# A change to a kernel

A Trainium2 kernel in raw Bass. Each change is traced through the code before it is run; then its result is given, and at the end why.

## The kernel

This version passes the check below. Parts that the changes do not touch are left out, as marked.

~~~python
from contextlib import ExitStack
import concourse.bass as bass
from concourse import mybir
ALU = mybir.AluOpType
ACT = mybir.ActivationFunctionType
AX_X = mybir.AxisListType.X
F32 = mybir.dt.float32
F32R = mybir.dt.float32r
BF16 = mybir.dt.bfloat16
I32 = mybir.dt.int32
U32 = mybir.dt.uint32
P = 128
Q = 32
NQ = P // Q
FT = 256
# ... lines 16 to 19 left out
def ssm_moe_layer(nc, x, W_x, b_x, W_g, b_g, conv_w, conv_b, A_raw, B_ssm, C_ssm, W_dt, b_dt,
                  W_out, b_out, ln_g, ln_b, W1, b1, W2, b2, out):
    B, L, D = x.shape
    H, S = A_raw.shape
    E, _, DFF = W1.shape
    assert D == P and H % P == 0 and DFF % P == 0 and L % P == 0
    NTOK = B * L
    NT = NTOK // P
# ... lines 28 to 31 left out
    CH = 512
    NCH = NTOK // CH
    TPC = CH // P
    NG = P // NQ
# ... lines 36 to 42 stand in the diff
    XT8 = NT // 8
    GB = 4
    NGATE = B // GB
    FH = FT // P
# ... lines 47 to 49 left out
    with ExitStack() as ctx:
        def sb(name, shape, dt=F32):
            return ctx.enter_context(nc.sbuf_tensor(name, shape, dt))
        def sem(name):
            return ctx.enter_context(nc.semaphore(name))
        xs_dram = nc.dram_tensor("sorted_tokens", [ROWS, D], F32).ap()
        ys_dram = nc.dram_tensor("sorted_outputs", [ROWS, D], F32).ap()
        xn_dram = nc.dram_tensor("normalised_tokens", [NTOK, D], F32).ap()
        RA = sb("RA", [P, NTOK])
        RB = sb("RB", [P, HB, NTOK])
        RC = sb("RC", [P, HB, NTOK])
        XN = RA[:, :].rearrange("p (t d) -> p t d", d=D)
        UT = [RA[:, :].rearrange("p (g c) -> p g c", g=NG), RC[:, 0, :].rearrange("p (g c) -> p g c", g=NG)]
        YT = [RC[:, 1, :], RA[:, :]]
        INTRA = RB[:, 0, 0:NTOK // 2].rearrange("p (g m) -> p g m", m=2 * Q)
        NGRP = HB * NG
        INJ = RB[:, 1, 0:NGRP * NQ * S].rearrange("p (g m) -> p g m", m=NQ * S)
        READ = RB[:, 1, NGRP * NQ * S:NGRP * NQ * S + NPAIR * P].rearrange("p (r m) -> p r m", m=P)
        RR = sb("RR", [P, 7 * CH], F32R)
        NSLOT = 4
# ... lines 70 to 83 stand in the diff
        eb = [AR[:, (4 + s) * CH:(5 + s) * CH] for s in range(2)]
        junk = AR[:, 6 * CH:7 * CH]
        W2S = [AR[:, s * DFF:(s + 1) * DFF].rearrange("p (k d) -> p k d", k=KB) for s in range(3)]
        RAWX = sb("RAWX", [P, DFF])
        W1RAW = [AR[:, 3 * CH:4 * CH], AR[:, 9 * CH:10 * CH], AR[:, 10 * CH:11 * CH], RAWX[:, :]]
        def raw_slot(k):
            return k + 1 if k < 2 else 0 if k % 2 == 0 else 3
# ... lines 91 to 98 stand in the diff
        VC = sb("VC", [P, 8 + E * KB])
        bx, bg, bdt, cb = (VC[:, 2 * n:2 * n + 2] for n in range(4))
# ... lines 101 to 104 left out
        WoT = sb("WoT", [P, HB, D])
        b2s = sb("b2s", [P, 3, D])
        b2p = sb("b2p", [P, D])
        lng = sb("lng", [P, D])
        lnb = sb("lnb", [P, D])
        bo = sb("bo", [P, D])
        bor = sb("bor", [P, D])
        bop = sb("bop", [P, D], BF16)
# ... lines 113 to 147 left out
        def carve(region, n, dt=F32):
# ... lines 149 to 171 left out
        EX = carve(RC1, NS2).rearrange("p (b s j) -> p b s j", b=HB, s=S)
        ER = carve(RC1, HB * S * Q).rearrange("p (b s j) -> p b s j", b=HB, s=S)
# ... lines 174 to 188 left out
        VV = [batch(RB[:, 1, o4:], k) for o4 in (0, 2 * TH, TH, 3 * TH) for k in range(2)]
        assert NB8 == 8 and NG * P == NTOK // 2 and NG * NQ * S == NTOK // 4 and PPB * P == NTOK // 4
        PS = ctx.enter_context(nc.psum_tensor("PS", [P, 8, 512], F32))
        ps = [PS[:, n, :] for n in range(8)]
# ... lines 193 to 214 left out
        s_step = sem("pool_steps")
        s_step2 = sem("sync_steps")
# ... lines 217 to 243 left out
        s_needr = sem("blocks_needed_in_a_row")
# ... lines 245 to 252 left out
        s_ue = [sem(f"u_stored_{hb}") for hb in range(HB)]
# ... lines 254 to 259 left out
        s_earg = sem("exponents_ready")
        s_eexp = sem("decays_ready")
# ... lines 262 to 267 left out
        s_xs = sem("sorted_tile_loaded")
        s_tt = sem("sorted_tile_transposed")
        s_xtr = sem("sorted_tile_in_place")
        s_xlo = sem("sorted_tile_low_ready")
        s_m1 = [sem(f"expert_{n}_hidden") for n in "ab"]
        s_re = [sem(f"expert_{n}_relu") for n in "ab"]
# ... lines 274 to 276 left out
        s_yst = sem("expert_output_stored")
# ... lines 278 to 290 left out
        s_fo = sem("output_ready")
        s_out = sem("output_stored")
# ... lines 293 to 299 stand in the diff
        XSR = ROWS // P
        NZ = -(-XSR // ZR)
        YR = (ROWS - NTOK) // P
        NY = -(-YR // ZR)
        small = [(vrows[0:2, :], b_x.rearrange("(b p) -> b p", p=P)), (vrows[2:4, :], b_g.rearrange("(b p) -> b p", p=P)),
# ... lines 305 to 309 left out
                 (Cssm[:, :, :], C_ssm.rearrange("(b p) s -> p b s", p=P)),
                 (lng[:, :], ln_g.rearrange("(o d) -> o d", o=1).broadcast_to([P, D])),
# ... lines 312 to 317 stand in the diff
            eng.wait_ge(s_bnd, 1)
            return [0, *nc.values_load_multi_w_load_instructions(tsi[0:1, :], engines=(eng.engine,), min_val=1, max_val=MAXT)[1]]
# ... lines 320 to 326 stand in the diff
                sp.dma_start(dst, src, allow_slow_non_contiguous=True).then_inc(s_small, 16)
            sp.wait_ge(s_zero, 1)
            for n in range(NZ):
                w = min(ZR, XSR - n * ZR) * D
                sp.dma_start(xs_z[:, n * ZR * D:n * ZR * D + w], ZERO[:, 0:w]).then_inc(s_fill, 16)
            for n in range(NY):
                w = min(ZR, YR - n * ZR) * D
                sp.dma_start(ys_dram[NTOK:ROWS, :].rearrange("(p r) d -> p (r d)", p=P)[:, n * ZR * D:n * ZR * D + w],
# ... lines 335 to 345 left out
            def load_w2(k):
                sp.dma_start(W2S[k % 3], W2[k % E].rearrange("(k p) d -> p k d", p=P)).then_inc(s_w2[k % 3], 16)
                sp.dma_start(b2s[:, k % 3, :], b2[k % E:k % E + 1, :].broadcast_to([P, D])).then_inc(s_w2[k % 3], 16)
            for c in range(6):
# ... lines 350 to 372 stand in the diff
            load_w1(2)
            load_w1(3)
            load_w2(2)
            for g in range(E):
                if 1 <= g < E - 1:
                    sp.wait_ge(s_m2, bounds[g])
                    load_w2(g + 2)
                if 1 <= g <= E - 3:
                    if g == 1:
                        sp.wait_ge(s_ws, 3)
                    else:
# ... lines 384 to 406 stand in the diff
            sp.wait_ge(s_yps, PPB)
            sp.wait_ge(s_xnd, 16 * NCH)
# ... lines 409 to 428 left out
        def _(pool):
# ... lines 430 to 434 left out
            nc.gpsimd.memset(identity[:, :], 0.0).then_inc(s_const, 1)
# ... lines 436 to 452 left out
            for q in range(QT):
                pool.wait_ge(s_nmr, q + 1)
                for t in range(PIECES[q], PIECES[q + 1] - NACT[q]):
                    ins = nc.gpsimd.tensor_scalar(XN[:, t, :], XN[:, t, :], mean[:, t:t + 1], rstd[:, t:t + 1],
                                                  ALU.subtract, ALU.mult)
                ins.then_inc(s_nrm, 1)
                if q == QT - 2:
                    pool.wait_ge(s_wr, 2)
                    pool.wait_ge(s_wh, 2)
                    nc.gpsimd.tensor_tensor(PW[:, 1, :, :].rearrange("p j m -> p (j m)"), WT,
                                            PW[:, 0, :, :].rearrange("p j m -> p (j m)").bitcast(F32), ALU.subtract).then_inc(s_wl, 1)
# ... lines 464 to 467 left out
            for t in range(NT + NSLOT):
                if t >= NSLOT:
                    pool.wait_ge(s_scat[t % NSLOT], 16 * (t // NSLOT))
                    pool.sem_inc(s_ready, 1)
                if t < NT:
                    nc.gpsimd.indirect_dma_start(out=xs_dram, in_=XN[:, t, :], in_offset=None,
                                                 out_offset=bass.IndirectOffsetOnAxis(ap=posi[:, t:t + 1], axis=0)
# ... lines 475 to 481 stand in the diff
                pool.wait_ge(s_w2[g % 3], 32 * (g // 3 + 1))
                pool.wait_ge(s_w2[(g + 1) % 3], 32 * ((g + 1) // 3 + 1))
                if g >= 1:
                    pool.wait_ge(s_yad, bounds[g])
                nc.gpsimd.tensor_tensor(b2p[:, :], b2s[:, g % 3, :], b2s[:, (g + 1) % 3, :], ALU.add).then_inc(s_b2, 1)
                pool.wait_ge(s_b2, 3 * g + 1)
                nc.gpsimd.tensor_scalar(b2p[:, :], b2p[:, :], 0.5, 0.0, ALU.mult, ALU.add).then_inc(s_b2, 1)
                pool.wait_ge(s_b2, 3 * g + 2)
                pool.wait_ge(s_small, 16 * NSMALL)
                nc.gpsimd.tensor_tensor(b2p[:, :], b2p[:, :], lnb[:, :], ALU.add).then_inc(s_b2, 1)
                pool.wait_ge(s_b2, 3 * g + 3)
                if 1 <= g < E - 1:
                    k = g + 2
                    pool.wait_ge(s_wph, k - 2)
                    nc.gpsimd.tensor_tensor(W1l[k % 3], W1RAW[raw_slot(k)], W1h[k % 3].bitcast(F32), ALU.subtract
                                            ).then_inc(s_wps, 1)
# ... lines 498 to 510 stand in the diff
                if n >= NAR:
                    pool.wait_ge(s_xb, n - NAR + 1)
                for t in range(TB8):
                    nc.gpsimd.indirect_dma_start(out=GA[n][:, t, :], out_offset=None, in_=ys_dram,
                                                 in_offset=bass.IndirectOffsetOnAxis(
# ... lines 516 to 523 left out
        def _(act):
            act.sem_inc(s_ysb, 1)
            nc.scalar.preload_act_table_set("natural_log_exp_and_others")
# ... lines 527 to 530 left out
            def quarter(q):
# ... lines 532 to 535 left out
                nc.scalar.activation(rstd[:, c], lt[5][:, c], ACT.Exp, scale=-0.5).then_inc(s_lny, 1)
            def high(s, i):
# ... lines 538 to 540 left out
                nc.scalar.activation(xh[s], ps[s], ACT.Copy, accum_out=sumx[:, bass.ds(i * 2 + s, 1)]).then_inc(s_hi[s], 1)
# ... lines 542 to 550 left out
            def weights():
                act.wait_ge(s_wt, 4 * HB)
                PWH = PW[:, 0, :, :].rearrange("p j m -> p (j m)")
                for b, n in ((0, 4 * P), (1, 2 * P)):
                    w = slice(b * 4 * P, b * 4 * P + n)
                    nc.scalar.activation(WT[:, w], ps[b][:, 0:n], ACT.Copy).then_inc(s_wr, 1)
                    nc.scalar.activation(PWH[:, w], ps[b][:, 0:n], ACT.Copy).then_inc(s_wh, 1)
                nc.scalar.activation(WoT[:, :, :].rearrange("p b d -> p (b d)"), ps[3][:, 2 * P:4 * P], ACT.Copy).then_inc(s_wo, 1)
            for q in range(QT):
                quarter(q)
                if q == QT - 1:
                    act.wait_ge(s_vt, 1)
                    nc.scalar.activation(VC[:, :], ps[2][:, 0:8 + E * KB], ACT.Copy).then_inc(s_vc, 1)
# ... lines 564 to 571 left out
            def softplus(c, blocks=range(HB)):
                for hb in blocks:
                    act.wait_ge(s_min[hb], c + 1)
                    nc.scalar.activation(eb[hb], mb[hb], ACT.Exp).then_inc(s_exp[hb], 1)
# ... lines 576 to 585 left out
            nc.scalar.activation(sv[:, :, :], sv[:, :, :], ACT.Exp).then_inc(s_asq, 1)
            act.wait_ge(s_asq, 1)
            nc.scalar.activation(sv[:, :, :], sv[:, :, :], ACT.Ln, bias=1.0).then_inc(s_asq, 1)
            bounds = expert_bounds(act)
            with act.Fori(1, NCH // 2 - 1) as i:
# ... lines 591 to 594 left out
            high(1, NCH // 2 - 1)
            gate_input(NCH - 3)
            softplus(NCH - 2)
            gate_input(NCH - 2)
            def high_weights(k):
                act.wait_ge(s_w1[raw_slot(k)], 16)
# ... lines 601 to 608 stand in the diff
            softplus(NCH - 1, [1])
            nc.scalar.preload_act_table_set("sigmoid_and_others")
            NPIECE = HB * NGATE
            RCF = RC[:, :, :].rearrange("p b t -> p (b t)")
            def gate_piece(n):
                z = RCF[:, bass.ds(n * (GB * L), GB * L)]
                nc.scalar.activation(z, z, ACT.Sigmoid, scale=-1.0).then_inc(s_sig, 1)
# ... lines 616 to 623 stand in the diff
            for g in range(E):
                if g == 2:
# ... lines 626 to 636 stand in the diff
                    act.wait_ge(s_w1[raw_slot(k)], 16 * raw_loads(k))
                    nc.scalar.activation(W1h[k % 3], W1RAW[raw_slot(k)], ACT.Copy).then_inc(s_wph, 1)
                with act.Fori(bounds[g], bounds[g + 1]) as i:
                    for n in range(2):
                        e = (g + n) % E
                        for k in range(KB):
                            if k % 2 == 0:
                                act.wait_ge(s_m1[n], i * KB + (k + 2))
                            nc.scalar.activation(HID[n][:, k, :], ps[2 * n + k // 2][:, (k % 2) * FT:(k % 2 + 1) * FT],
                                                 ACT.Relu, bias=B1C[:, e, k:k + 1]).then_inc(s_re[n], 1)
                    place_tile(i + 1)
# ... lines 648 to 660 stand in the diff
                for k in range(2):
                    r = 2 * q + k
                    nc.scalar.activation(D0[q % 2][:, k * BC:(k + 1) * BC], cmask[:, :], ACT.Identity,
                                         scale=A32[:, r:r + 1]).then_inc(s_d0, 1)
# ... lines 665 to 667 left out
            for r in range(NPAIR):
# ... lines 669 to 672 left out
                nc.scalar.activation(UT[hb][:, 2 * rp:2 * rp + 2, :],
                                     PS[:, 2 + 2 * (r % 3):4 + 2 * (r % 3), 0:BC], ACT.Copy).then_inc(s_yev, 1)
# ... lines 675 to 683 left out
            for g in range(NT // 4):
# ... lines 685 to 692 left out
                if g + 1 in CUT:
# ... lines 694 to 696 left out
                    nc.scalar.activation(f[2], f[0], ACT.Ln, scale=1.0 / D, bias=epst).then_inc(s_actl, 1)
                    act.wait_ge(s_actl, k + 1)
                    nc.scalar.activation(f[3], f[2], ACT.Exp, scale=-0.5).then_inc(s_fy, 1)
            scale_groups(NF - 1)
        @block.vector
        def _(dve):
# ... lines 703 to 731 left out
            def statistics(q):
# ... lines 733 to 747 left out
                V.scalar_tensor_tensor(lt[1][:, c], lt[3][:, c], 1.0 / D, lt[2][:, c], ALU.mult, ALU.add).then_inc(s_lnv, 1)
# ... lines 749 to 779 left out
            def low(s, i):
                dve.wait_ge(s_hi[s], i + 1)
                V.tensor_tensor(xl[s], ps[s], xh[s].bitcast(F32), ALU.subtract).then_inc(s_lo[s], 1)
# ... lines 783 to 790 left out
            V.tensor_tensor(PA, ps[6], PI, ALU.add).then_inc(s_rkd, 1)
# ... lines 792 to 796 left out
            link(V.scalar_tensor_tensor(pad, ts9[:, 0:E], float(FT), e9[:, 0:E], ALU.mult, ALU.subtract))
            PA3 = PA.rearrange("p (e t) -> p e t", e=E)
            link(V.tensor_tensor(PA3, pad.rearrange("p (e o) -> p e o", o=1).broadcast_to([P, E, NT]), PA3, ALU.add))
# ... lines 800 to 803 left out
            def clamp(c, hb):
                dve.wait_ge(s_pr[0][hb], c + 1)
                if not isinstance(c, int) or c:
                    dve.wait_ge(s_exp[hb], c)
                V.scalar_tensor_tensor(mb[hb], ps[2 + hb], bdt[:, hb:hb + 1], softc.broadcast_to([P, CH]), ALU.add, ALU.min,
                                       accum_out=acc2[:, hb, bass.ds(c, 1)]).then_inc(s_min[hb], 1)
            def split_low(k):
                dve.wait_ge(s_wsh, k + 1)
# ... lines 812 to 818 stand in the diff
                if not last and not (isinstance(c, int) and c == 0):
                    low(1 - s, i + s)
                if last:
                    dve.wait_ge(s_hi[0], NCH // 2)
                    dve.wait_ge(s_hi[1], NCH // 2)
# ... lines 824 to 827 left out
                if last:
                    dve.wait_ge(s_sumv, 1)
                    V.scalar_tensor_tensor(bdtm[:, :], bdt, float(NTOK), ps[1][:, 0:HB], ALU.mult, ALU.add
                                           ).then_inc(s_sumr, 1)
                for hb in range(HB):
                    dve.wait_ge(s_pr[1][hb], c + 1)
                    V.tensor_tensor(RB[:, hb, bass.ds(c * CH, CH)], ps[4 + hb], bx[:, hb:hb + 1].broadcast_to([P, CH]),
                                    ALU.add).then_inc(s_ue[hb], 1)
# ... lines 836 to 847 left out
            link(V.scalar_tensor_tensor(qf, pad, -1.0, tile256.broadcast_to([P, E]), ALU.mult, ALU.add))
# ... lines 849 to 854 left out
            link(V.scalar_tensor_tensor(cnt[:, 1:2], cnt[:, 0:1], blk[:, 1:2], ONE[:, 0:1], ALU.subtract, ALU.add))
            V.scalar_tensor_tensor(need[:, :], cnt[:, 1:2], 1.0, ONE[:, 0:1], ALU.max, ALU.mult).then_inc(s_need, 1)
# ... lines 857 to 865 stand in the diff
                dve.wait_ge(s_ln[hb], NCH)
                dve.wait_ge(s_ue[hb], NCH)
# ... lines 868 to 870 left out
            link(V.tensor_tensor(dtv[:, :, 1], bdtm[:, :], dtv[:, :, 1], ALU.subtract))
            link(V.tensor_tensor(dtv[:, :, 0], dtv[:, :, 0], dtv[:, :, 1], ALU.add))
            link(V.tensor_scalar(dtv[:, :, 0], dtv[:, :, 0], 1.0 / NTOK, DT_MIN, ALU.mult, ALU.max))
# ... lines 874 to 883 left out
            for hb in range(HB):
                for n in range(NGATE):
# ... lines 886 to 889 left out
                    link(V.tensor_scalar(TG, u, cwn[:, hb, 1:2], cbn[:, hb:hb + 1], ALU.mult, ALU.add))
                    link(V.scalar_tensor_tensor(t3[:, :, 1:L], u3[:, :, 0:L - 1], cwn[:, hb, 0:1], t3[:, :, 1:L],
# ... lines 892 to 900 stand in the diff
                        dve.wait_ge(s_xt[0], NCH // 2)
                        dve.wait_ge(s_xt[1], NCH // 2)
                    w = GB * NC
                    link(V.transpose(UT[hb][:, :, n * w:(n + 1) * w].rearrange("p g c -> p c g"),
# ... lines 905 to 910 stand in the diff
                V.tensor_tensor(EX[:, hb], av[:, hb].broadcast_to([P, S, Q + 1]),
                                jv[:, :].rearrange("p (o j) -> p o j", o=1).broadcast_to([P, S, Q + 1]), ALU.mult)
# ... lines 913 to 921 stand in the diff
            V.tensor_reduce(wmean[:, 0:HB], WoT[:, :, :], AX_X, ALU.add)
            link(V.tensor_reduce(wmean[:, HB:HB + 1], bo[:, :], AX_X, ALU.add))
            for b in range(HB):
                V.scalar_tensor_tensor(WoT[:, b, :], wmean[:, b:b + 1].broadcast_to([P, D]), -1.0 / D, WoT[:, b, :],
                                       ALU.mult, ALU.add)
            link(V.scalar_tensor_tensor(bo[:, :], wmean[:, HB:HB + 1].broadcast_to([P, D]), -1.0 / D, bo[:, :],
                                        ALU.mult, ALU.add))
            link(V.tensor_copy(bop[:, :], bo[:, :]))
            link(V.tensor_tensor(bor[:, :], bo[:, :], bop[:, :], ALU.subtract))
            V.tensor_copy(bop[Q:2 * Q, :], bor[Q:2 * Q, :])
            link(V.tensor_copy(bop[2 * Q:, :], bor[2 * Q:, :]))
            link(V.tensor_tensor(bor[2 * Q:, :], bor[2 * Q:, :], bop[2 * Q:, :], ALU.subtract))
# ... lines 934 to 939 stand in the diff
            link(V.reciprocal(sv2[:, :, :], sv2[:, :, :]))
            link(V.tensor_tensor(sv[:, :, :], sv[:, :, :], sv2[:, :, :], ALU.mult))
# ... lines 942 to 944 left out
            for hb in range(HB):
                ins = V.tensor_tensor(KT[:, hb], EX[:, hb, :, 0:Q].rearrange("p s j -> p j s"),
                                      sv2[:, hb, :].rearrange("p (o s) -> p o s", o=1).broadcast_to([P, Q, S]), ALU.mult)
            link(ins)
            for hb in range(HB):
                ins = V.tensor_reduce(KP[:, hb, Q - 1:2 * Q - 1], KT[:, hb], AX_X, ALU.add)
# ... lines 951 to 965 stand in the diff
            dve.wait_ge(s_eexp, 2)
            for hb in range(HB):
                ins = V.tensor_tensor(IE[:, hb], ER[:, hb],
                                      sv[:, hb, :].rearrange("p (s o) -> p s o", o=1).broadcast_to([P, S, Q]), ALU.mult)
            link(ins)
            link(V.transpose(TB[:, 0:HB * S * Q].rearrange("p (b g s) -> p b s g", b=HB, s=S), IE))
            INJ5 = INJ.rearrange("p (b g) (q s) -> p b g q s", b=HB, q=NQ)
            for q in range(NQ):
                r = slice(Q * q, Q * q + Q)
# ... lines 975 to 980 stand in the diff
                    V.tensor_tensor(RD[:, hb, 0:Q, rep * S:(rep + 1) * S],
                                    EX[:, hb, :, 1:Q + 1].rearrange("p s j -> p j s"),
# ... lines 983 to 992 stand in the diff
                    src = slice(Q * q, Q * (q + 1))
                    dst = slice(Q * (2 * (q // 2) + ab), Q * (2 * (q // 2) + ab + 1))
# ... lines 995 to 1002 stand in the diff
            ins.then_inc(s_mat, 1)
# ... lines 1004 to 1013 left out
            dve.wait_ge(s_m2, bounds[E])
            for q in range(NDUO):
                if q >= 2:
                    dve.wait_ge(s_yps, 2 * q - 2)
                dve.wait_ge(s_d0, 2 * q + 2)
                dve.wait_ge(s_inj, q + 1)
                V.tensor_tensor_scan(SX[q % 2], D0[q % 2], ps[q % 2], 0.0, ALU.mult, ALU.add).then_inc(s_scan, 1)
                if q >= DPB:
                    y_piece(0, q - DPB)
                if q in (DPB - 2, DPB + 2, DPB + 5):
                    add_x((q - DPB + 2) // 3)
            dve.wait_ge(s_ytr, NYP)
            y_piece(1, 0)
            y_piece(1, 1)
            def scale_batch(k):
# ... lines 1029 to 1032 left out
                link(V.scalar_tensor_tensor(b_, sq, EPS * D, a, ALU.add, ALU.mult))
                link(V.scalar_tensor_tensor(a, b_, -0.5 / D, c15.broadcast_to([P, w]), ALU.mult, ALU.add))
# ... lines 1035 to 1044 left out
            def gain(n):
                w = 4 * len(by_scalar(n))
                dve.wait_ge(s_fn, scaled(by_scalar(n)[-1])[0])
                part = VV[n][:, 0:w, :]
# ... lines 1049 to 1095 left out
            for h in (1, 0):
                part = VV[n][:, 4 * h:4 * h + 4, :]
# ... lines 1098 to 1103 left out
                V.tensor_tensor(part, part, GA[n][:, 4 * h:4 * h + 4, :], ALU.add).then_inc(s_fo, 1)
        @block.tensor
        def _(pe):
            T = nc.tensor
            pe.wait_ge(s_const, 6)
            pe.wait_ge(s_wraw, 64)
            for n in range(4 * HB):
                bank = n // 4 if n < 3 * HB else 3
# ... lines 1112 to 1114 left out
                T.transpose(ps[bank][:, (n % 4) * P:(n % 4 + 1) * P], src, identity[:, :]).then_inc(s_wt, 1)
            pe.wait_ge(s_small, 16 * NSMALL)
            R = 8 + E * KB
            T.transpose(ps[2][:, 0:R], vrows[:, :], identity[0:R, 0:R]).then_inc(s_vt, 1)
            def transpose_chunk(s, i):
# ... lines 1120 to 1125 left out
                for t in range(TPC):
                    ins = T.transpose(ps[s][:, t * P:(t + 1) * P], XN[:, t0 + t, :], identity[:, :])
                ins.then_inc(s_xt[s], 1)
            pe.wait_ge(s_wh, 2)
            transpose_chunk(0, 0)
            transpose_chunk(1, 0)
# ... lines 1132 to 1142 stand in the diff
                for j in parts:
                    free = (s_min, s_ue, s_ge)[j]
                    for hb in range(HB):
                        if not isinstance(c, int) or c:
                            pe.wait_ge(free[hb], c)
                        n, bank = j * HB + hb, ps[2 + 2 * j + hb]
                        T.matmul(bank, PW[:, 0, n, :], xh[s], start=True, stop=False)
                        T.matmul(bank, PW[:, 0, n, :], xl[s], start=False, stop=False)
                        T.matmul(bank, PW[:, 1, n, :], xh[s], start=False, stop=True).then_inc(s_pr[j][hb], 1)
# ... lines 1152 to 1159 left out
            bounds = expert_bounds(pe)
            for i in range(1, NCH // 2 - 1):
                transpose_chunk(1, i)
                project(0, i)
                transpose_chunk(0, i + 1)
                project(1, i)
# ... lines 1166 to 1172 stand in the diff
                for v in range(2):
                    ins = T.matmul(ps[1][:, hb:hb + 1], PW[:, v, hb, :].bitcast(F32), sumt[:, :], start=(v == 0), stop=(v == 1))
            ins.then_inc(s_sumv, 1)
            project(1, i, [1, 2])
            for hb in range(HB):
                pe.wait_ge(s_min[hb], NCH)
            for g in range(E):
# ... lines 1180 to 1183 left out
                with pe.Fori(bounds[g], bounds[g + 1]) as i:
                    pe.wait_ge(s_xlo, i + 1)
                    for n in range(2):
                        slot = (g + n) % 3
# ... lines 1188 to 1191 left out
                        for k in range(KB):
                            bank = ps[2 * n + k // 2][:, (k % 2) * FT:(k % 2 + 1) * FT]
                            w = slice(k * P, (k + 1) * P)
# ... lines 1195 to 1203 stand in the diff
                    pe.wait_ge(s_ysb, i + 1)
                    for n in range(2):
                        slot = (g + n) % 3
                        if n == 1:
                            pe.wait_ge(s_w2[slot], 32 * ((g + 1) // 3 + 1))
                        for k in range(KB):
                            pe.wait_ge(s_re[n], i * KB + (k + 1))
                            for h in range(FH):
                                ins = T.matmul(ps[5 + h][:, 0:D], HID[n][:, k, h * P:(h + 1) * P], W2S[slot][:, k, :],
# ... lines 1213 to 1215 left out
            def inject(q):
# ... lines 1217 to 1219 left out
                for k in range(2):
                    for ab in range(2):
                        g = 4 * dp + 2 * k + ab
                        u = UT[hb][:, g, :].rearrange("p (b c) -> p b c", c=NC)[:, :, 0:NC - 1]
                        for w in range(2):
                            r0 = 64 * w + 32 * ab
                            dst = ps[q % 2][r0:r0 + 32, k * BC:(k + 1) * BC].rearrange(
                                "p (b c) -> p b c", c=NC)[:, :, 1:NC]
                            ins = T.matmul(dst, INJ[:, hb * NG + g, 32 * w:32 * w + 32], u, start=True, stop=True)
                ins.then_inc(s_inj, 1)
            def out_bank(r, w):
                return ps[2 + 2 * (r % 3) + w][:, 0:BC]
            inject(0)
            for q in range(NDUO):
# ... lines 1234 to 1236 left out
                for k in range(2):
                    r = 2 * q + k
# ... lines 1239 to 1245 stand in the diff
                        g = 4 * dp + 2 * k + ab
                        for w in range(2):
                            h = slice(64 * w, 64 * w + 64)
                            T.matmul(out_bank(r, w)[64 * ab:64 * ab + 64, :], INTRA[h, hb * NG + g, :], UT[hb][h, g, :],
                                     start=True, stop=False)
                pe.wait_ge(s_scan, q + 1)
                for k in range(2):
                    r = 2 * q + k
                    for w in range(2):
                        rows = slice(64 * w, 64 * w + 64)
                        ins = T.matmul(out_bank(r, w), READ[rows, r, :], SX[q % 2][rows, k * BC:(k + 1) * BC],
# ... lines 1257 to 1304 left out
~~~

## The check

Each version is built for the chip and then run in the instruction-level simulator with its race detector on. The run must end, and the outputs must be finite and agree with the reference within bounds. A version can fail by a data race, a semaphore race, a deadlock, NaN or inf, wrong values, a read of memory that it has not written, or a refusal by the build. The simulator fills memory that was never written with NaN and refuses most reads of bytes that still belong to an earlier tile. The race detector takes semaphore waits and drains, with what follows from them, as order. Queue order serves between TensorE's matmuls and transposes, except in the row-tile case below; on another engine it does not order a compute instruction's write after an earlier compute instruction's read, whatever the distance. It also counts as data races, when nothing orders them, two engines on one PSUM bank and 32-partition quadrant, reads included; two matmuls from different row tiles of one tiling mode into one bank and quadrant; and two Pool instructions in which different Q7 cores both read or both write the same 16 partitions, the cores being counted from each operand's start partition. A wait on an engine's compute instruction covers its earlier compute instructions. Most reads of SBUF or PSUM bytes last written under another tensor's name are refused, padding included.

## Change 1, to the kernel above

~~~diff
--- before.py
+++ after.py
@@ -36,7 +36,7 @@
     NPAIR = HB * NG // 2
     PPB = NG // 2
     MAXT = (NTOK + E * (FT - 1)) // FT
-    ROWS = (MAXT + 2) * FT
+    ROWS = (MAXT + 3) * FT
     PIECES = [0, NT // 8, NT // 2, NT]
     QT = len(PIECES) - 1
     NACT = [6, 12, 23]
@@ -70,14 +70,18 @@
         iot = sb("iot", [P, 2 + E])
         tile1, tile256, e64 = iot[:, 0:1], iot[:, 1:2], iot[:, 2:2 + E]
         need = sb("need", [P, 1], I32)
-        needr = sb("needr", [1, MAXT + 2], I32)
+        needr = sb("needr", [1, MAXT + 3], I32)
         xh = [RR[:, s * CH:(s + 1) * CH] for s in range(2)]
         xl = [RR[:, (2 + s) * CH:(3 + s) * CH] for s in range(2)]
         PW = RR[:, 4 * CH:4 * CH + 2 * 3 * HB * P].rearrange("p (v j m) -> p v j m", v=2, m=P)
         W1h = [RR[:, o * DFF:(o + 1) * DFF] for o in (0, 1, 4)]
         W1l = [RR[:, o * DFF:(o + 1) * DFF] for o in (2, 3, 5)]
         XT = sb("XT", [P, 2 * FT], F32R)
-        XTF = sb("XTF", [P, FT])
+        XTF = sb("XTF", [P, 2 * FT])
+        XSIN = sb("XSIN", [P, 2 * FT])
+        NTT = MAXT + 1
+        TEXP = 25
+        assert TEXP < NTOK // FT
         AR = sb("AR", [P, 11 * CH])
         ZERO = AR[:, 0:2 * CH]
         mb = [AR[:, (2 + s) * CH:(3 + s) * CH] for s in range(2)]
@@ -91,8 +95,7 @@
         def raw_loads(k):
             return sum(raw_slot(j) == raw_slot(k) for j in range(k + 1))
         HID = [AR[:, (4 + 2 * n) * CH:(6 + 2 * n) * CH].rearrange("p (k t) -> p k t", k=KB) for n in range(2)]
-        XSIN = AR[:, 8 * CH:8 * CH + FT].rearrange("p (h d) -> p h d", h=FH)
-        YSB = AR[:, 8 * CH + FT:9 * CH].rearrange("p (h d) -> p h d", h=FH)
+        YSB = AR[:, 8 * CH:9 * CH]
         TG = AR[:, 9 * CH:11 * CH]
         identity = sb("identity", [P, P])
         vrows = sb("vrows", [8 + E * KB, P])
@@ -293,7 +296,7 @@
         x_v = x.rearrange("b (s p) d -> p (b s) d", p=P)
         out_v = out.rearrange("b (s p) d -> p (b s) d", p=P)
         xn_v = xn_dram.rearrange("(t p) d -> p t d", p=P)
-        xs_v = xs_dram.rearrange("(t h p) d -> t p h d", h=FH, p=P)
+        xs_v = xs_dram.rearrange("(t k b) (q a) -> q t b k a", k=FT // Q, b=Q, q=NQ)
         ys_v = ys_dram.rearrange("(t h p) d -> t p h d", h=FH, p=P)
         xs_z = xs_dram.rearrange("(p r) d -> p (r d)", p=P)
         ZR = 2 * CH // D
@@ -312,6 +315,10 @@
                  (lnb[:, :], ln_b.rearrange("(o d) -> o d", o=1).broadcast_to([P, D])),
                  (bo[:, :], b_out.rearrange("(o d) -> o d", o=1).broadcast_to([P, D]))]
         NSMALL = len(small)
+        def slot(i):
+            return bass.ds((i & 1) * FT, FT)
+        def tile_of(region, i):
+            return region[:, slot(i)].rearrange("p (h d) -> p h d", h=FH)
         def gate_cols(n):
             return slice(n * GB * L, (n + 1) * GB * L)
         def expert_bounds(eng):
@@ -320,7 +327,7 @@
         block = ctx.enter_context(nc.Block())
         @block.sync
         def _(sp):
-            sp.sem_inc(s_yst, 16)
+            sp.sem_inc(s_yst, 32)
             for q in range(8):
                 sp.dma_start(XN[:, q * XT8:(q + 1) * XT8, :], x_v[:, q * XT8:(q + 1) * XT8, :]).then_inc(s_x[q], 16)
             for dst, src in small:
@@ -350,23 +357,31 @@
                 store_xn(c)
             bounds = expert_bounds(sp)
             sp.wait_ge(s_need, 1)
-            sp.dma_start(needr[:, :], need[0:MAXT + 2, 0:1], allow_slow_non_contiguous=True).then_inc(s_needr, 16)
+            sp.dma_start(needr[:, :], need[0:MAXT + 3, 0:1], allow_slow_non_contiguous=True).then_inc(s_needr, 16)
             for c in range(6, 12):
                 store_xn(c)
             sp.wait_ge(s_needr, 16)
             def wait_rows(i):
                 sp.wait_ge(s_ready, sp.value_load(needr[0:1, i], min_val=1, max_val=NT))
+            def load_tile(t):
+                for q in range(NQ):
+                    part = xs_v[q][t] if isinstance(t, int) else xs_v[q][bass.ds(t, 1)].rearrange("o b k a -> b (o k) a")
+                    sp.dma_start(XSIN[Q * q:Q * q + Q, slot(t)].rearrange("p (k a) -> p k a", a=Q), part).then_inc(s_xs, 16)
             wait_rows(slice(0, 1))
-            sp.dma_start(XSIN, xs_v[0]).then_inc(s_xs, 16)
+            load_tile(0)
             sp.wait_ge(s_fill, 16 * NZ)
             sp.wait_ge(s_fily, 16 * NY)
             for s in range(2):
                 load_w2(s)
+            wait_rows(slice(1, 2))
+            sp.wait_ge(s_xs, 16 * NQ)
+            load_tile(1)
             for c in range(12, NCH):
                 store_xn(c)
             sp.wait_ge(s_tt, 1)
-            wait_rows(slice(1, 2))
-            sp.dma_start(XSIN, xs_v[1]).then_inc(s_xs, 16)
+            wait_rows(slice(2, 3))
+            sp.wait_ge(s_xs, 2 * 16 * NQ)
+            load_tile(2)
             for hb in range(HB):
                 sp.wait_ge(s_exp[hb], NCH)
                 sp.wait_ge(s_min[hb], NCH)
@@ -384,23 +399,29 @@
                         sp.wait_ge(s_wps, g - 1)
                     load_w1(g + 3)
                 with sp.Fori(bounds[g], bounds[g + 1]) as i:
+                    sp.wait_ge(s_xs, i * (16 * NQ) + 3 * 16 * NQ)
+                    sp.sem_inc(s_step2, 1)
                     sp.wait_ge(s_tt, i + 2)
-                    wait_rows(bass.ds(i + 2, 1))
-                    sp.dma_start(XSIN, xs_v[bass.ds(i + 2, 1)].rearrange("o p h d -> p (o h) d")).then_inc(s_xs, 16)
+                    sp.sem_inc(s_step2, 1)
+                    wait_rows(bass.ds(i + 3, 1))
+                    sp.sem_inc(s_step2, 1)
+                    load_tile(i + 3)
                     sp.wait_ge(s_yad, i + 1)
-                    sp.dma_start(ys_v[bass.ds(i, 1)].rearrange("o p h d -> p (o h) d"), YSB).then_inc(s_yst, 16)
+                    sp.sem_inc(s_step2, 1)
+                    sp.wait_ge(s_yst, i * 16 + 32)
+                    sp.sem_inc(s_step2, 1)
+                    sp.dma_start(ys_v[bass.ds(i, 1)].rearrange("o p h d -> p (o h) d"), tile_of(YSB, i)).then_inc(s_yst, 16)
             def load_x(n):
                 sp.dma_start(XB[n] if n in PLAIN else GA[n], x_v[:, n * TB8:(n + 1) * TB8, :]).then_inc(s_xg[n], 16)
             def load_xn(n):
                 sp.dma_start(VV[n], xn_v[:, n * TB8:(n + 1) * TB8, :]).then_inc(s_xr[n], 16)
+            sp.wait_ge(s_xs, bounds[E] * (16 * NQ) + 3 * 16 * NQ)
+            sp.sem_inc(s_xs, 16 * NQ * (NTT - NTOK // FT - 3))
             sp.wait_ge(s_m2, bounds[E])
             sp.sem_inc(s_step2, 1)
-            sp.wait_ge(s_yst, bounds[E] * 16 + 16)
+            sp.wait_ge(s_yst, bounds[E] * 16 + 32)
             sp.sem_inc(s_step2, 1)
-            sp.wait_ge(s_xs, bounds[E] * 16 + 32)
-            sp.sem_inc(s_step2, 1)
-            sp.wait_ge(s_tt, bounds[E] + 1)
-            sp.sem_inc(s_step2, 1)
+            sp.wait_ge(s_tt, NTT)
             sp.wait_ge(s_mat, 1)
             for n in range(NPL):
                 load_x(n)
@@ -475,7 +496,7 @@
                                                  ).then_inc(s_scat[t % NSLOT], 16)
             def low_part(i):
                 pool.wait_ge(s_xtr, i + 1)
-                nc.gpsimd.tensor_tensor(XT[:, FT:2 * FT], XTF[:, :], XT[:, 0:FT].bitcast(F32), ALU.subtract
+                nc.gpsimd.tensor_tensor(XT[:, FT:2 * FT], XTF[:, slot(i)], XT[:, 0:FT].bitcast(F32), ALU.subtract
                                         ).then_inc(s_xlo, 1)
             bounds = expert_bounds(pool)
             for g in range(E):
@@ -498,13 +519,13 @@
                 with pool.Fori(bounds[g], bounds[g + 1]) as i:
                     low_part(i + 1)
                     pool.wait_ge(s_ysb, i + 2)
-                    nc.gpsimd.tensor_tensor(YSB, YSB, b2p[:, :].rearrange("p (o d) -> p o d", o=1).broadcast_to([P, FH, D]),
+                    nc.gpsimd.tensor_tensor(tile_of(YSB, i), tile_of(YSB, i), b2p[:, :].rearrange("p (o d) -> p o d", o=1).broadcast_to([P, FH, D]),
                                             ALU.add).then_inc(s_yad, 1)
             pool.wait_ge(s_m2, bounds[E])
             pool.sem_inc(s_step, 1)
-            pool.wait_ge(s_xs, bounds[E] * 16 + 32)
-            pool.sem_inc(s_step, 1)
-            pool.wait_ge(s_yst, bounds[E] * 16 + 16)
+            pool.sem_inc(s_xlo, NTT - NTOK // FT)
+            pool.wait_ge(s_tt, NTT)
+            pool.wait_ge(s_yst, bounds[E] * 16 + 32)
             pool.sem_inc(s_step, 1)
             pool.wait_ge(s_mat, 1)
             for n in range(NB8):
@@ -601,8 +622,7 @@
                 nc.scalar.activation(W1h[k], W1RAW[raw_slot(k)], ACT.Copy).then_inc(s_wsh, 1)
             high_weights(0)
             act.wait_ge(s_tt, 1)
-            nc.scalar.activation(XTF[:, :], ps[0][:, 0:FT], ACT.Copy)
-            nc.scalar.activation(XT[:, 0:FT], ps[0][:, 0:FT], ACT.Copy).then_inc(s_xtr, 1)
+            nc.scalar.activation(XT[:, 0:FT], XTF[:, 0:FT], ACT.Copy).then_inc(s_xtr, 1)
             softplus(NCH - 1, [0])
             gate_input(NCH - 1)
             high_weights(1)
@@ -616,8 +636,7 @@
             def place_tile(i):
                 act.wait_ge(s_tt, i + 1)
                 act.wait_ge(s_xlo, i)
-                nc.scalar.activation(XTF[:, :], ps[4][:, 0:FT], ACT.Copy)
-                nc.scalar.activation(XT[:, 0:FT], ps[4][:, 0:FT], ACT.Copy).then_inc(s_xtr, 1)
+                nc.scalar.activation(XT[:, 0:FT], XTF[:, slot(i)], ACT.Copy).then_inc(s_xtr, 1)
             for hb in range(HB):
                 act.wait_ge(s_ge[hb], NCH)
                 act.wait_ge(s_ln[hb], NCH)
@@ -626,11 +645,6 @@
                     with act.If(bounds[2] < NPIECE):
                         with act.Fori(bounds[2], NPIECE) as n:
                             gate_piece(n)
-                    nc.scalar.preload_act_table_set("natural_log_exp_and_others")
-                    act.wait_ge(s_earg, 1)
-                    nc.scalar.activation(EX, EX, ACT.Exp).then_inc(s_eexp, 1)
-                if g == 3:
-                    nc.scalar.activation(ER, ER, ACT.Exp).then_inc(s_eexp, 1)
                 if 1 <= g < E - 1:
                     k = g + 2
                     act.wait_ge(s_m2, bounds[g])
@@ -648,13 +662,16 @@
                     if g < 2:
                         with act.If(i < NPIECE):
                             gate_piece(nc.s_assert_within(i, 0, NPIECE - 1, skip_runtime_bounds_check_because="the If"))
+                    with act.If(i == TEXP):
+                        nc.scalar.preload_act_table_set("natural_log_exp_and_others")
+                        act.wait_ge(s_earg, 1)
+                        nc.scalar.activation(EX, EX, ACT.Exp).then_inc(s_eexp, 1)
+                        nc.scalar.activation(ER, ER, ACT.Exp).then_inc(s_eexp, 1)
                     act.wait_ge(s_m2, i + 1)
                     act.wait_ge(s_yst, i * 16 + 16)
                     for h in range(FH):
-                        ins = nc.scalar.activation(YSB[:, h, :], ps[5 + h][:, 0:D], ACT.Copy, scale=0.5)
+                        ins = nc.scalar.activation(YSB[:, bass.ds((i & 1) * FT + h * D, D)], ps[5 + h][:, 0:D], ACT.Copy, scale=0.5)
                     ins.then_inc(s_ysb, 1)
-            act.wait_ge(s_xlo, bounds[E] + 1)
-            act.sem_inc(s_xtr, 1)
             def decay(q):
                 if q >= 2:
                     act.wait_ge(s_scan, q - 1)
@@ -812,7 +829,17 @@
                 V.tensor_tensor(W1l[k % 3], W1RAW[raw_slot(k)], W1h[k % 3].bitcast(F32), ALU.subtract).then_inc(s_ws, 1)
             def low_tile(i):
                 dve.wait_ge(s_xtr, i + 1)
-                V.tensor_tensor(XT[:, FT:2 * FT], XTF[:, :], XT[:, 0:FT].bitcast(F32), ALU.subtract).then_inc(s_xlo, 1)
+                V.tensor_tensor(XT[:, FT:2 * FT], XTF[:, slot(i)], XT[:, 0:FT].bitcast(F32), ALU.subtract
+                                ).then_inc(s_xlo, 1)
+            done = [0]
+            def tiles_to(n):
+                for i in range(done[0], min(n, NTT)):
+                    dve.wait_ge(s_xs, 16 * NQ * (i + 1))
+                    if i >= 2:
+                        dve.wait_ge(s_xlo, i - 1)
+                    V.transpose(XTF[:, slot(i)].rearrange("p (k b) -> p k b", b=Q),
+                                XSIN[:, slot(i)].rearrange("p (k a) -> p k a", a=Q)).then_inc(s_tt, 1)
+                    done[0] = i + 1
             def step(s, i, last=False):
                 c = i * 2 + s
                 clamp(c, 0)
@@ -857,9 +884,11 @@
             with dve.Fori(1, NCH // 2 - 1) as i:
                 step(0, i)
                 step(1, i)
+            tiles_to(1)
             step(0, NCH // 2 - 1)
             step(1, NCH // 2 - 1, last=True)
             split_low(1)
+            tiles_to(3)
             bounds = expert_bounds(dve)
             for hb in range(HB):
                 dve.wait_ge(s_min[hb], NCH)
@@ -892,9 +921,12 @@
                                                 ALU.mult, ALU.add))
                     link(V.scalar_tensor_tensor(t3[:, :, 0:L - 1], u3[:, :, 1:L], cwn[:, hb, 2:3], t3[:, :, 0:L - 1],
                                                 ALU.mult, ALU.add))
+                    due = 4 * (hb * NGATE + n)
+                    tiles_to(3 + (22 * (due + 2)) // 64)
                     dve.wait_ge(s_sig, hb * NGATE + n + 1)
                     link(V.tensor_tensor(TG, TG, z, ALU.mult))
                     link(V.tensor_tensor(z, u, TG, ALU.subtract))
+                    tiles_to(3 + (22 * (due + 3)) // 64)
                     if hb == 0 and n == 0:
                         dve.wait_ge(s_ready, NT)
                         dve.wait_ge(s_xnd, 16 * NCH)
@@ -905,6 +937,7 @@
                                      z.rearrange("p (c i) -> p c i", i=Q)))
                     if hb == 0 and n == 0:
                         split_weights(2)
+                    tiles_to(3 + (22 * (due + 4)) // 64)
             dve.wait_ge(s_jv, 2)
             av = aval[:, :, :].rearrange("p b (s o) -> p b s o", o=1)
             for hb in range(HB):
@@ -913,9 +946,12 @@
                 ins = V.tensor_tensor(ER[:, hb], av[:, hb].broadcast_to([P, S, Q]),
                                       jr[:, :].rearrange("p (o j) -> p o j", o=1).broadcast_to([P, S, Q]), ALU.mult)
             ins.then_inc(s_earg, 1)
+            tiles_to(26)
             for n in range(3 * NTOK // 2 // CH):
                 hb, c = (0, n * CH) if n < NCH // 2 else (1, n * CH - NTOK // 2)
                 V.memset(RB[:, hb, c:c + CH], 0.0)
+                if n in (11, 23):
+                    tiles_to(27 + n // 12)
             V.memset(KP.rearrange("p b j -> p (b j)"), 0.0)
             dve.wait_ge(s_const, 6)
             dve.wait_ge(s_wo, 1)
@@ -934,6 +970,7 @@
             link(V.tensor_copy(bop[2 * Q:, :], bor[2 * Q:, :]))
             link(V.tensor_reduce(half4[:, :, :], identity[:, :].rearrange("p (q h s) -> p h q s", q=NQ, h=2), AX_X, ALU.add))
             link(V.tensor_reduce(half[:, :], half4[:, :, :], AX_X, ALU.add))
+            tiles_to(29)
             dve.wait_ge(s_eexp, 1)
             V.tensor_scalar(sv[:, :, :], EX[:, :, :, 1], -1.0, None, ALU.add)
             link(V.tensor_scalar(sv2[:, :, :], Aneg[:, :, :], 1e-6, None, ALU.add))
@@ -951,15 +988,19 @@
             link(ins)
             TO = TA[:, 0:HB * Q * Q].rearrange("p (b i j) -> p b i j", b=HB, j=Q)
             TT = TB[:, 0:HB * Q * Q].rearrange("p (b g i) -> p b g i", b=HB, i=Q)
+            tiles_to(30)
             for j in range(Q):
                 ins = V.tensor_copy(TO[:, :, :, j], KP[:, :, Q - 1 - j:2 * Q - 1 - j])
             link(ins)
+            tiles_to(31)
             link(V.transpose(TB[:, 0:HB * Q * Q].rearrange("p (b g i) -> p b i g", b=HB, i=Q), TO))
             IN5 = INTRA.rearrange("p (b g) (w i) -> p b g w i", b=HB, i=Q)
             for q in range(NQ):
                 r = slice(Q * q, Q * q + Q)
                 for hb in range(HB):
                     ins = V.tensor_copy(IN5[r, hb, :, q % 2, :], TT[r, hb])
+                if q % 2:
+                    tiles_to(32 + q // 2)
             link(ins)
             IE = TA[:, 0:HB * S * Q].rearrange("p (b s j) -> p b s j", b=HB, s=S)
             IT = TB[:, 0:HB * S * Q].rearrange("p (b g s) -> p b g s", b=HB, s=S)
@@ -975,6 +1016,7 @@
                 for hb in range(HB):
                     ins = V.tensor_copy(INJ5[r, hb, :, q, :], IT[r, hb])
             link(ins)
+            tiles_to(34)
             RD = TA.rearrange("p (b i x) -> p b i x", b=HB, x=Q)
             for hb in range(HB):
                 for rep in range(Q // S):
@@ -983,10 +1025,12 @@
                                     Cssm[:, hb, :].rearrange("p (o s) -> p o s", o=1).broadcast_to([P, Q, S]), ALU.mult)
                     ins = V.tensor_copy(RD[:, hb, Q, rep * S:(rep + 1) * S], EX[:, hb, :, Q])
             link(ins)
+            tiles_to(35)
             for hb in range(HB):
                 ins = V.transpose(TB.rearrange("p (b g i) -> p b i g", b=HB, i=Q + 1)[:, hb],
                                   RD[:, hb])
             link(ins)
+            tiles_to(36)
             RT = TB.rearrange("p (r a i) -> p a r i", a=2, i=Q + 1)
             for ab in range(2):
                 for q in range(NQ):
@@ -995,8 +1039,11 @@
                     m = Q * (2 * ab + q % 2)
                     V.tensor_scalar(READ[dst, :, m:m + Q], RT[src, ab, :, 0:Q], half[src, q % 2:q % 2 + 1], None, ALU.mult)
                     ins = V.tensor_scalar(AP2[dst, q % 2, :], RT[src, ab, :, Q], half[src, q % 2:q % 2 + 1], None, ALU.mult)
+                if ab == 0:
+                    tiles_to(37)
             link(ins)
             link(V.tensor_tensor(A32[:, :], AP2[:, 0, :], AP2[:, 1, :], ALU.add))
+            tiles_to(NTT)
             dve.wait_ge(s_re[0], bounds[E] * KB)
             for n in range(2):
                 ins = V.memset(ps[n][:, :].rearrange("p (b c) -> p b c", c=NC)[:, :, 0], 0.0)
@@ -1132,11 +1179,6 @@
             pe.wait_ge(s_oh, 1)
             T.matmul(ps[6], NUL, OH, start=True, stop=True).then_inc(s_rank, 1)
             T.matmul(ps[7], ONEB, OH, start=True, stop=True).then_inc(s_rank, 1)
-            def transpose_tile(i, bank):
-                pe.wait_ge(s_xs, i * 16 + 16)
-                for h in range(FH):
-                    ins = T.transpose(ps[bank][:, h * P:(h + 1) * P], XSIN[:, h, :], identity[:, :])
-                ins.then_inc(s_tt, 1)
             def project(s, i, parts=range(3)):
                 c = i * 2 + s
                 pe.wait_ge(s_lo[s], i + 1)
@@ -1166,7 +1208,6 @@
             i = NCH // 2 - 1
             transpose_chunk(1, i)
             project(0, i)
-            transpose_tile(0, 0)
             project(1, i, [0])
             pe.wait_ge(s_sumx, 1)
             for hb in range(HB):
@@ -1195,9 +1236,6 @@
                             T.matmul(bank, W1h[slot][:, w], XT[:, 0:FT], start=True, stop=False)
                             T.matmul(bank, W1h[slot][:, w], XT[:, FT:2 * FT], start=False, stop=False)
                             T.matmul(bank, W1l[slot][:, w], XT[:, 0:FT], start=False, stop=True).then_inc(s_m1[n], 1)
-                    if g == 0:
-                        pe.wait_ge(s_ue[0], NCH)
-                    transpose_tile(i + 1, 4)
                     if g == 0:
                         pe.wait_ge(s_ue[1], NCH)
                         pe.wait_ge(s_ge[0], NCH)
@@ -1239,7 +1277,6 @@
                     if r >= 3:
                         pe.wait_ge(s_yev, r - 2)
                     if r == 1:
-                        pe.wait_ge(s_xtr, bounds[E] + 1)
                         pe.wait_ge(s_ysb, bounds[E] + 1)
                         pe.sem_inc(s_step3, 1)
                     for ab in range(2):
~~~

### Trace

1. Hunks in order.
 - ROWS and `needr` grow by one tile. `XTF` doubles, `XSIN` becomes its own tensor [P, 2*FT], and `YSB` takes both halves of AR[8CH:9CH].
 - `xs_v` is re-viewed as `"(t k b) (q a) -> q t b k a"`. `slot` and `tile_of` are new.
 - SP: `s_yst` is seeded with 32, four DMAs load each tile (`s_xs` +64), loads run three ahead, and `s_xs` gets a tail increment.
 - Pool: slotted reads, and a tail increment of `s_xlo`.
 - ACT: `place_tile` reads `XTF`, the exps move into `If(i == TEXP)`, and the tail wait on `s_xlo` and increment of `s_xtr` go.
 - DVE: `tiles_to` does the transposes. PE: `transpose_tile`, `s_ue[0]` and the tail `s_xtr` wait go.

2. Sizes. `NG * P == NTOK // 2` with NG = 32 gives NTOK = 8192, so NCH = 16 and NT = 64. TG's 1024 columns are GB*L, so L = 256, NGATE = 8 and there are 16 gate pieces. E is not printed. E = 8 would give MAXT = 39 and NTT = 40. The real tile count T = bounds[E] lies in 32..MAXT.

3. Is the transposed layout right? The load puts xs[256t+32k+b, 32q+a] at XSIN[32q+b, 32k+a]. The Vector transpose works on 32×32 blocks, so XTF[32q+a, 32k+b] receives that element. That is feature on the partition and token 32k+b on the column, the layout the matmuls used before. Source and destination are fp32 in SBUF and start in the same quadrant. Values match.

4. SBUF space. Growth is 1024 + 2048 + 4 bytes per partition. Printed large tensors after the change: RA/RB/RC 163840, RR 14336, AR 22528, XT 2048, XTF 2048, XSIN 2048, RAWX 2048, together 208896. identity, vrows, WoT, b2s, b2p, lng, lnb, bo, bor and bop add 6400, making 215296. The Trainium skill's figure is about 208 KiB usable (212992) out of 224 KiB active. Without the growth the printed items already make 212224, before iot, VC, needr and some 35 unseen lines of allocations, in a version that builds. So the build's true limit probably lies above 208 KiB. The total cannot be formed, and a refusal stays possible.

5. XSIN reuse. load_tile(2) overwrites slot 0 after `s_tt >= 1`. In the loop, load_tile(i+3) uses the slot of tile i+1 after `sp.wait_ge(s_tt, i + 2)`. At i = 0, tile 3 replaces tile 1 after two transposes; at i = 20, tile 23 replaces tile 21 after 22. Each load also waits for every earlier load: at i = 0 `s_xs >= 192`. Only one tile's DMAs are in flight, so DVE's `64*(i+1)` cannot be met by a later tile's partial increments.

6. XTF reuse. DVE writes tile i after `s_xlo >= i-1`. Tile 2 needs 1, which is `low_tile(0)`; tile 28 needs 27, which is low_part(26). That subtraction waited for `s_xtr >= 27`, so ACT's read is covered as well. The call of `low_tile(0)` is unseen. `split_low(0)`'s call is likewise unseen, before the printed `split_low(1)`, which leaves room for both inside the last step.

7. XT. `place_tile(i + 1)` follows ACT waits on `s_m1[n]` through i*KB+KB for both n, so the PE has finished reading tile i. `s_xlo >= i+1` covers the previous low part.

8. YSB. With the seed of 32, ACT's `i * 16 + 16` at i = 2 needs 48, so store 0 is done. The same slot is reused only then. SP's `i * 16 + 32` before store i means stores 0..i-1 have landed, so one store is in flight. Pool's add touches the slot after `s_ysb >= i+2`, and the store waits for `s_yad >= i+1`.

9. Can gate pieces and tiles lock? ACT's piece m follows place_tile(m+1), needing `s_tt >= m+2`. Before its `s_sig` wait DVE has issued 3 + 22*(4m+2)//64 tiles: 3 at m = 0, 14 at m = 8, 24 at m = 15, against 2, 10 and 17. Conversely tile t needs Pool's iteration t-3, and ACT's earlier iterations directly ask DVE only for `s_tt`, for the `s_xlo` of `low_tile(0)` and, at i = 25, for `s_earg`.

10. What of `split_weights(2)`? It comes after tiles_to(4), so tile 3 must have loaded. SP loads it at i = 0, inside g = 0 if expert 0 owns a tile. `expert_bounds` loads the bounds with `min_val=1`, so expert 0 owns at least one tile.

11. The exps. At i = 25 ACT first does place_tile(26), needing `s_tt >= 27`, then waits for `s_earg`. DVE reaches `s_earg` after 25 tiles, then tiles_to(26), 27, 28 and 29. Tile 28 needs low_part(26), which needs only place_tile(26). SP loads tile 28 at i = 25 after `s_yad >= 25`. Only then comes `s_eexp`. No cycle forms, and T ≥ 32 makes i = 25 certain to occur.

12. The tail. DVE transposes NTT tiles while T+3 are loaded. SP waits for 64T+192, then adds 64*(NTT-35); the total 64*(T+NTT-32) reaches 64*NTT since T ≥ 32. For `s_xlo`, T+1 plus NTT-32 exceeds NTT-2. Extra tiles reread old written XSIN bytes, and nobody uses the result. The highest load is tile T+2 ≤ MAXT+2, inside the enlarged ROWS.

13. Does Pool's `sem_inc(s_xlo, ...)` precede low_part(T)? No line waits on low_part(T) itself; the ACT wait that did so is gone. DVE's tile T+2 overwrites slot(T) after `s_xlo >= T+1`, which either Pool increment could meet in principle. The Trainium skill warns that a sequencer-only increment does not show completion. Here the increment also sits behind `s_m2 >= bounds[E]` and Pool's wait for `s_ysb >= T+1`, and under the check a wait on an engine's compute instruction covers its earlier compute instructions. If `sem_inc` counts as such an instruction, the order holds; this remains the weakest link.

14. Removed PE waits. Bank 4 no longer holds tile transposes. The first write there is `out_bank(1, 0)`. DVE's last read of bank 4 precedes its `s_ue[1]` increment, and the PE waits for `s_ue[1] >= NCH`, which covers it. Bank 0's earlier readers are covered by `s_lo[0]` in `project`.

15. Activation tables. Between the moved preload and the tail, ACT uses Relu, Copy and Identity. Sigmoid pieces end by i = 15 or at g = 2, and the latter empties whatever bounds[2] left. Exp therefore runs under its own set.

16. Weighing. No certain fault appears. Possible ones are the space limit and a race on `s_xlo`/XTF at the tail. The riskiest new access is the XTF rewrite, closed in the steady state by `dve.wait_ge(s_xlo, i - 1)`. A pass is the likelier result.

Verdict before the run: it passes the check (chance of passing: 66 in 100).

### Result

The version failed with a semaphore race.

~~~text
SemaphoreRace: DVE (I-4394) waits for semaphore $205 sorted_tile_low_ready >= 38, which can be met by Pool (I-1963) (incremented it to 38) and also by Pool (I-1990) (incremented it to 46): on hardware the wait may pass after either.
~~~

## Trying a fix

Step 13 found it. The message's 38 is `low_part(T)` with T = 37; 46 is Pool's tail `sem_inc` of NTT - 32 = 8. DVE's 38 is tile 39's `i - 1`. Pool must wait for `s_xlo` at `bounds[E] + 1` before that increment.

~~~diff
--- before.py
+++ after.py
@@ -524,4 +524,5 @@
             pool.wait_ge(s_m2, bounds[E])
             pool.sem_inc(s_step, 1)
+            pool.wait_ge(s_xlo, bounds[E] + 1)
             pool.sem_inc(s_xlo, NTT - NTOK // FT)
             pool.wait_ge(s_tt, NTT)
~~~

The tail increment now follows completion of every counted subtraction, so it cannot replace `low_part(37)` in DVE's wait for 38. Pool has already issued that subtraction, and DVE supplies its tile before the tail, so the new wait closes no cycle. The tail increment of `s_xs` already has such a wait. The remaining risk is a second fault in the later phase, where removed ACT and PE waits may have guarded memory reused in left-out lines. Chance of passing: 80 in 100.

The patched version passed the check.

The run confirms that waiting on `s_xlo` at `bounds[E] + 1` cures the fault, on the inputs drawn and not on a chip. The patch orders the real subtractions before the made-up increments. It gives up only the freedom to add those while `low_part(T)` still runs. The change stays whole. Other tile counts and the feared reuse in left-out lines are not proven safe, only not seen to fail.

## Why change 1 failed

For a wait for at least a count, an increment that it did not count and that could replace one it counted must be ordered after the wait or after the increments it counted. The race message reports a breach of this rule at DVE's wait for 38. Before the change no printed line incremented `s_xlo` on its own. The Trainium skill says the sequencer runs semaphore operations without awaiting earlier engine work, so on a chip Pool's `sem_inc` could overtake `low_part(T)`. The slot's last tile feeds no matmul, so the outputs look safe (not run).

The trace in hindsight. Step 13 found the place and then talked itself out of it. It leaned on "Pool's wait for `s_ysb >= T+1`" and on the rule that a wait covers an engine's earlier instructions. But `s_ysb` is incremented by ACT, and it depends on Pool's `low_part` calls only up to `low_part(T-1)`. Waiting on it says nothing about the last one. The step also asked whether `sem_inc` "counts as such an instruction", although the skill's warning, which it had just cited, answers that against it.

Tracing what `s_ysb` and `s_m2` need would have settled it: PE's `pe.wait_ge(s_xlo, i + 1)` at the last trip asks for T, while `low_part(i + 1)` raises the count to T+1. The step's sentence that no line waits on `low_part(T)` itself is false, since DVE's wait for T+1 before tile T+2 counts that increment. Its next sentence had even written that either increment could meet that wait.

Step 12 checked for `s_xlo` only that the total suffices, not who supplies each count. On `s_xs` the same tail pattern already had its wait for all real increments. Step 4's space worry did not materialise, as the build ran.

To carry over. When a change adds a standalone semaphore increment, check that each wait that does not count it, or every increment that such a wait counts, is ordered before it. A wait on another engine's semaphore shows that the issuing engine's own last instruction is done only if that increment depends on that instruction.
